# Relation-aware graph attention with time bias, residual and row normalisation

A Trainium2 kernel in raw Bass, and a series of changes to it. Each change is traced through the code, then its result is given.

The kernel walks over all 128-row tiles in a software pipeline: each engine runs `step(q, loop)`, which handles tile q for attention, tile q + 9 for scores and tile q + 12 for preparation, with a `Fori` over pairs of batches. Tensor transposes x, multiplies the lower triangle of the scores in float32r hi and lo parts, transposes blocks for the upper triangle, and multiplies the probabilities by x. Scalar makes the hi copies of xT, ax and pT, the slope terms and the exponentials; Vector makes the scaled rows, the lo parts of xT and pT, the masked scores with their row minimum, the residual and the row moments; Pool makes masks, the hi part of x and the lo parts of x and ax, and applies the normalisation; the sync queue moves the tiles. Buffers are mostly double-buffered, and counting semaphores order every handover, with a multiple of the loop variable added to the waited count. A flag computed from the extreme row minima sends inputs the fast path cannot treat to a slower general path.

## The inputs

The reference program's inputs, by name, type and shape:

~~~text
x: float32 [16, 1024, 256]
adj: int32 [16, 1024, 1024]
L0_gnn_a_rel: float32 [5, 256]
L0_gnn_t_rel: float32 [5, 64]
L0_gnn_time_w: float32 [64]
~~~

## The kernel

This version passes the check below.

~~~python
import math
from contextlib import ExitStack
import concourse.bass as bass
from concourse import mybir
ALU = mybir.AluOpType
ACT = mybir.ActivationFunctionType
AX_X = mybir.AxisListType.X
F32 = mybir.dt.float32
F32R = mybir.dt.float32r
BF16 = mybir.dt.bfloat16
I32 = mybir.dt.int32
P = 128
BANK = 512
NEG = -9.0e15
SLOPE = 0.2
EPS = 1e-5
MASKED = 2.0 ** 80
SUSPECT = 2.0 ** 78
ROUND = 1.5 * 2.0 ** 23
TWO_PI_HI = 6.28125
TWO_PI_MID = float.fromhex("0x1.fb4p-10")
TWO_PI_LO = 2.0 * math.pi - TWO_PI_HI - TWO_PI_MID
RSQRT_MAGIC = float(0x5F3759DF)
NEWTON_STEPS = 3
NEWTON_OPS = 3 + 3 * NEWTON_STEPS
SETS = [
    [[(1, 0, 2), (0, 0, 1)], [(2, 0, 3)]],
    [[(3, 0, 4)]],
    [[(4, 0, 3)]],
    [[(4, 3, 2)], [(5, 0, 3)]],
    [[(5, 3, 3)], [(6, 0, 4)]],
    [[(6, 4, 3)]],
    [[(7, 0, 4)]],
    [[(7, 4, 4)]],
]
GROUPS = sum(len(s) for s in SETS)
GROUPS_BEFORE = [sum(len(s) for s in SETS[:k]) for k in range(len(SETS))]
GROUPS_TO_ROW = [max(n + 1 for n, g in enumerate(sum(SETS, [])) if any(r == row for r, _, _ in g)) for row in range(8)]
ADJ_SLOTS = 4
PREP = 12
SCORES = 9
PAIR = 16
def triangle(row):
    return (2, 0)[row] if row < 2 else row * (row + 1) // 2
def relation_attention(nc: bass.Bass, x: bass.AP, adj: bass.AP, a_rel: bass.AP, t_rel: bass.AP, time_w: bass.AP,
                       out: bass.AP):
    B, N, D = x.shape
    R, T = t_rel.shape
    TILES = N // P
    ALL = B * TILES
    DC = D // P
    HALVES = N // BANK
    PER = BANK // P
    BLOCKS = triangle(TILES)
    assert TILES == len(SETS) and PAIR == 2 * TILES and ALL % PAIR == 0
    with ExitStack() as ctx:
        def sb(name, shape, dt=F32):
            return ctx.enter_context(nc.sbuf_tensor(name, shape, dt))
        def psum(name, shape):
            return ctx.enter_context(nc.psum_tensor(name, shape, F32))
        def sem(name):
            return ctx.enter_context(nc.semaphore(name))
        ident = sb("ident", [P, P])
        ones = sb("ones", [P, P])
        a_cols = sb("a_cols", [P, DC, R])
        neg_a = sb("neg_a", [P, DC, P])
        w_col = sb("w_col", [T, 1])
        t_cols = sb("t_cols", [T, R])
        phase = sb("phase", [T, 4, R])
        c_all = sb("c_all", [P, R])
        neg_c = sb("neg_c", [P, 2])
        x_rows = sb("x_rows", [P, PAIR, D])
        x_hi = sb("x_hi", [P, 2, TILES, D], F32R)
        x_lo = sb("x_lo", [P, 2, TILES, D], F32R)
        xT_hi = sb("xT_hi", [P, 2, DC, N], F32R)
        xT_lo = sb("xT_lo", [P, 2, DC, N], F32R)
        ax = sb("ax", [P, 2, DC, P])
        ax_hi = sb("ax_hi", [P, TILES, DC, P], F32R)
        ax_lo = sb("ax_lo", [P, TILES, DC, P], F32R)
        slope = sb("slope", [P, 2, BANK])
        scores = sb("scores", [P, 2, BLOCKS, P])
        adj_rows = sb("adj_rows", [P, ADJ_SLOTS, N], I32)
        mask = sb("mask", [P, 2, N], BF16)
        probs = sb("probs", [P, 2, N])
        pT_hi = sb("pT_hi", [P, 2, TILES, P], F32R)
        pT_lo = sb("pT_lo", [P, 2, TILES, P], F32R)
        y = sb("y", [P, 2, TILES, D])
        lows = sb("lows", [P, PAIR, 2])
        low = sb("low", [P, PAIR])
        sums = sb("sums", [P, PAIR])
        inv = sb("inv", [P, PAIR])
        stats = sb("stats", [P, PAIR, 6])
        moments = sb("moments", [P, 2, TILES, 2])
        rstd = sb("rstd", [P, 2, TILES])
        shift = sb("shift", [P, 2, TILES])
        newton = sb("newton", [P, TILES])
        extremes = sb("extremes", [P, 2, TILES])
        suspect = sb("suspect", [P, 4])
        flag = sb("flag", [1, 1], I32)
        ps_scores = psum("ps_scores", [P, 2, BANK])
        ps_sT = psum("ps_sT", [P, N])
        ps_pT = psum("ps_pT", [P, TILES, P])
        ps_o = psum("ps_o", [P, D])
        ps_x = psum("ps_x", [P, DC, P])
        g_x = x_rows[:, 0:TILES, :]
        g_xT = scores[:, 0, 0:2 * TILES, :].rearrange("p (k c) i -> p k (c i)", k=DC)
        g_ax = scores[:, 0, 2 * TILES:2 * TILES + R * DC, :].rearrange("p (r k) i -> p r k i", r=R)
        g_biased = scores[:, 1, 0:TILES, :].rearrange("p c i -> p (c i)")
        g_leaky = scores[:, 1, TILES:2 * TILES, :].rearrange("p c i -> p (c i)")
        g_pT = scores[:, 1, 2 * TILES:3 * TILES, :]
        g_alpha = probs[:, 0, :]
        g_adj = adj_rows[:, 0, :]
        g_is_rel = adj_rows[:, 1, :]
        g_y = y[:, 0, 0, :]
        g_out = y[:, 0, 1, :]
        params_loaded = sem("params_loaded")
        ident_zero = sem("ident_zero")
        ident_ready = sem("ident_ready")
        setup_step = sem("setup_step")
        angles_ready = sem("angles_ready")
        cosines_ready = sem("cosines_ready")
        time_terms_ready = sem("time_terms_ready")
        c_summed = sem("c_summed")
        c_ready = sem("c_ready")
        x_loaded = [sem(f"x_loaded_{k}") for k in range(PAIR // 2)]
        adj_loaded = [sem(f"adj_loaded_{k}") for k in range(ADJ_SLOTS)]
        out_stored = [sem(f"out_stored_{k}") for k in range(2)]
        mask_ready = sem("mask_ready")
        x_hi_ready = sem("x_hi_ready")
        x_lo_ready = sem("x_lo_ready")
        xT_ready = sem("xT_ready")
        xT_hi_ready = sem("xT_hi_ready")
        xT_lo_ready = sem("xT_lo_ready")
        ax_ready = sem("ax_ready")
        ax_hi_ready = sem("ax_hi_ready")
        ax_lo_ready = sem("ax_lo_ready")
        group_multiplied = sem("group_multiplied")
        slope_ready = sem("slope_ready")
        group_stored = sem("group_stored")
        sT_ready = sem("sT_ready")
        masked_part = sem("masked_part")
        low_ready = sem("low_ready")
        probs_ready = sem("probs_ready")
        pT_ready = sem("pT_ready")
        pT_hi_ready = sem("pT_hi_ready")
        pT_lo_ready = sem("pT_lo_ready")
        o_ready = sem("o_ready")
        inv_ready = sem("inv_ready")
        y_ready = sem("y_ready")
        stats_ready = sem("stats_ready")
        moments_ready = sem("moments_ready")
        extremes_step = sem("extremes_step")
        norm_step = sem("norm_step")
        norm_ready = sem("norm_ready")
        applied = sem("applied")
        suspect_step = sem("suspect_step")
        suspect_ready = sem("suspect_ready")
        suspects_summed = sem("suspects_summed")
        flag_ready = sem("flag_ready")
        g_x_loaded = sem("g_x_loaded")
        g_adj_loaded = sem("g_adj_loaded")
        g_stored = sem("g_stored")
        g_xT_ready = sem("g_xT_ready")
        g_xT_copied = sem("g_xT_copied")
        g_ax_ready = sem("g_ax_ready")
        g_scores_ready = sem("g_scores_ready")
        g_biased_ready = sem("g_biased_ready")
        g_cleared = sem("g_cleared")
        g_is_rel_ready = sem("g_is_rel_ready")
        g_leaky_ready = sem("g_leaky_ready")
        g_selected = sem("g_selected")
        g_peak = sem("g_peak")
        g_low_ready = sem("g_low_ready")
        g_probs_ready = sem("g_probs_ready")
        g_pT_ready = sem("g_pT_ready")
        g_pT_copied = sem("g_pT_copied")
        g_o_ready = sem("g_o_ready")
        g_inv_ready = sem("g_inv_ready")
        g_y_ready = sem("g_y_ready")
        g_stats_ready = sem("g_stats_ready")
        g_moments_ready = sem("g_moments_ready")
        g_rstd_step = sem("g_rstd_step")
        g_normed = sem("g_normed")
        x_blocks = x.rearrange("b (t p) d -> p (b t) d", p=P)
        out_blocks = out.rearrange("b (t p) d -> p (b t) d", p=P)
        adj_tiles = adj.rearrange("b (t p) j -> p (b t) j", p=P)
        def until(engine, semaphore, count, loop, per_pair):
            if loop is not None:
                engine.wait_ge(semaphore, loop * per_pair + count)
            elif count > 0:
                engine.wait_ge(semaphore, count)
        def until_all(engine, loop, *needs):
            if loop is None:
                for semaphore, count, per_pair in needs:
                    until(engine, semaphore, count, loop, per_pair)
                return
            values = [engine.to_reg(loop * per_pair + count) for _, count, per_pair in needs]
            engine.wait_ge(ident_ready, 1)
            for (semaphore, _, _), value in zip(needs, values):
                engine.wait_ge(semaphore, value)
        def steps(engine, step, first, last):
            for q in range(first, PAIR):
                step(q, None)
            with engine.Fori(1, ALL // PAIR - 1) as pair:
                for q in range(PAIR):
                    step(q, pair)
            for q in range(ALL - PAIR, last):
                step(q, None)
        def present(index, loop):
            return loop is not None or 0 <= index < ALL
        block = ctx.enter_context(nc.Block())
        @block.sync
        def _(sp):
            def at(index, loop, size):
                return bass.ds(loop * PAIR + index, size) if loop is not None else slice(index, index + size)
            def load_params():
                with nc.allow_non_contiguous_dma(reason="a few hundred words of parameters, once"):
                    for k in range(DC):
                        sp.dma_start(a_cols[:, k, :], a_rel[:, k * P:(k + 1) * P].rearrange("r d -> d r")).then_inc(params_loaded, 16)
                    sp.dma_start(t_cols[:], t_rel.rearrange("r t -> t r")).then_inc(params_loaded, 16)
                    sp.dma_start(w_col[:], time_w.rearrange("(t a) -> t a", a=1)).then_inc(params_loaded, 16)
            def step(q, loop):
                g = q + PREP + 2
                if g % 2 == 0 and present(g, loop):
                    until(sp, y_ready, g + 2 - PAIR, loop, PAIR)
                    sp.dma_start(x_rows[:, g % PAIR:g % PAIR + 2, :], x_blocks[:, at(g, loop, 2), :]).then_inc(x_loaded[g % PAIR // 2], 16)
                j = q + 5
                if present(j, loop):
                    until(sp, mask_ready, j - ADJ_SLOTS + 1, loop, PAIR)
                    sp.dma_start(adj_rows[:, j % ADJ_SLOTS, :], adj_tiles[:, at(j, loop, 1), :].rearrange("p a j -> p (a j)")).then_inc(adj_loaded[j % ADJ_SLOTS], 16)
                if q % TILES == 6 and present(q - TILES, loop):
                    done = q - 6 - TILES
                    until(sp, applied, done + TILES, loop, PAIR)
                    sp.dma_start(out_blocks[:, at(done, loop, TILES), :], y[:, done // TILES % 2, :, :]).then_inc(out_stored[done // TILES % 2], 16)
            def general():
                with sp.Fori(0, B) as b:
                    sp.dma_start(g_x, x_blocks[:, bass.ds(b * TILES, TILES), :]).then_inc(g_x_loaded, 16)
                    with sp.Fori(0, TILES) as t:
                        sp.dma_start(g_adj, adj_tiles[:, bass.ds(b * TILES + t, 1), :].rearrange("p a j -> p (a j)")).then_inc(g_adj_loaded, 16)
                        sp.wait_ge(g_normed, b * TILES + t + 1)
                        sp.dma_start(out_blocks[:, bass.ds(b * TILES + t, 1), :].rearrange("p a d -> p (a d)"), g_out).then_inc(g_stored, 16)
                sp.wait_ge(g_stored, 16 * ALL)
            for q in range(-PREP - 2, -PREP):
                step(q, None)
            load_params()
            steps(sp, step, -PREP, ALL + TILES - 1)
            for stored in out_stored:
                sp.wait_ge(stored, 8 * B)
            sp.wait_ge(flag_ready, 1)
            with sp.If(sp.value_load(flag[0:1, 0:1]) != 0):
                general()
        @block.gpsimd
        def _(pool):
            pool.memset(ident[:], 0.0).then_inc(ident_zero, 1)
            pool.wait_ge(ident_zero, 1)
            pool.affine_select(out=ident[:], in_=ident[:], compare_op=ALU.not_equal, fill=1.0, base=0,
                               pattern=[[-1, P]], channel_multiplier=1).then_inc(ident_ready, 1)
            def make_mask(j, loop):
                until_all(pool, loop, (adj_loaded[j % ADJ_SLOTS], 16 * (j // ADJ_SLOTS + 1), 16 * PAIR // ADJ_SLOTS), (low_ready, j - 1, PAIR))
                pool.tensor_scalar(mask[:, j % 2, :], adj_rows[:, j % ADJ_SLOTS, :], -1.0, -MASKED, ALU.add, ALU.mult).then_inc(mask_ready, 1)
            def split_x(g, loop):
                half, c = g // TILES % 2, g % TILES
                until_all(pool, loop, (x_loaded[g % PAIR // 2], 16 * (g // PAIR + 1), 16),
                          (o_ready, (g // TILES - 1) * TILES, PAIR))
                pool.tensor_scalar(x_hi[:, half, c, :], x_rows[:, g % PAIR, :], 1.0, 1.0, ALU.mult, ALU.mult).then_inc(x_hi_ready, 1)
                until(pool, x_hi_ready, g + 1, loop, PAIR)
                pool.tensor_tensor(x_lo[:, half, c, :], x_rows[:, g % PAIR, :], x_hi[:, half, c, :].bitcast(F32),
                                   ALU.subtract).then_inc(x_lo_ready, 1)
            def split_ax(g, loop):
                until(pool, ax_hi_ready, g + 1, loop, PAIR)
                pool.tensor_tensor(ax_lo[:, g % TILES, :, :], ax[:, g % 2, :, :], ax_hi[:, g % TILES, :, :].bitcast(F32),
                                   ALU.subtract).then_inc(ax_lo_ready, 1)
            def apply_norm(g, loop):
                half, c = g // TILES % 2, g % TILES
                until_all(pool, loop, (norm_ready, g // TILES + 1, 2))
                pool.tensor_scalar(y[:, half, c, :], y[:, half, c, :], rstd[:, half, c:c + 1], shift[:, half, c:c + 1],
                                   ALU.mult, ALU.add).then_inc(applied, 1)
            def step(q, loop):
                if present(q + 2, loop):
                    make_mask(q + 2, loop)
                if present(q + PREP, loop):
                    split_ax(q + PREP, loop)
                if present(q + TILES, loop):
                    split_x(q + TILES, loop)
                if 1 <= q % TILES <= 4:
                    for g in range(2):
                        g += q - q % TILES - TILES + 2 * (q % TILES - 1)
                        if present(g, loop):
                            apply_norm(g, loop)
            steps(pool, step, -PREP, ALL + TILES - 1)
        @block.scalar
        def _(act):
            act.wait_ge(angles_ready, 1)
            act.activation(phase[:, 1, :], phase[:, 0, :], ACT.Sin).then_inc(cosines_ready, 1)
            def copy_pT(q, loop):
                for h in range(HALVES):
                    until(act, pT_ready, 2 * q + h + 1, loop, 2 * PAIR)
                    if h == 0:
                        until(act, o_ready, q - 1, loop, PAIR)
                    act.activation(pT_hi[:, q % 2, h * PER:(h + 1) * PER, :], ps_pT[:, h * PER:(h + 1) * PER, :],
                                   ACT.Copy).then_inc(pT_hi_ready, 1)
            def slopes(s, loop):
                for k, group in enumerate(SETS[s % TILES]):
                    n = s // TILES * GROUPS + GROUPS_BEFORE[s % TILES] + k
                    width = P * sum(count for _, _, count in group)
                    until(act, group_multiplied, n + 1, loop, 2 * GROUPS)
                    until(act, group_stored, n - 1, loop, 2 * GROUPS)
                    act.activation(slope[:, n % 2, 0:width], ps_scores[:, n % 2, 0:width], ACT.Identity,
                                   bias=neg_c[:, 1:2], scale=SLOPE).then_inc(slope_ready, 1)
            def copy_xT(g, loop):
                until(act, xT_ready, g + 1, loop, PAIR)
                until(act, group_multiplied, (g // TILES - 1) * GROUPS, loop, 2 * GROUPS)
                c = g % TILES * P
                act.activation(xT_hi[:, g // TILES % 2, :, c:c + P], ps_x[:], ACT.Copy).then_inc(xT_hi_ready, 1)
            def exponentials(q, loop):
                until(act, low_ready, q + 1, loop, PAIR)
                act.activation(probs[:, q % 2, :], probs[:, q % 2, :], ACT.Exp, bias=low[:, q % PAIR:q % PAIR + 1],
                               scale=-1.0, accum_out=sums[:, q % PAIR:q % PAIR + 1]).then_inc(probs_ready, 1)
            def copy_ax(g, loop):
                until(act, ax_ready, g + 1, loop, PAIR)
                until(act, group_multiplied, (g // TILES - 1) * GROUPS + GROUPS_TO_ROW[g % TILES], loop, 2 * GROUPS)
                act.activation(ax_hi[:, g % TILES, :, :], ax[:, g % 2, :, :], ACT.Copy).then_inc(ax_hi_ready, 1)
            def step(q, loop):
                if present(q, loop):
                    copy_pT(q, loop)
                if present(q + PREP, loop):
                    copy_xT(q + PREP, loop)
                if present(q + 1, loop):
                    exponentials(q + 1, loop)
                if present(q + PREP, loop):
                    copy_ax(q + PREP, loop)
                if q == -SCORES:
                    act.wait_ge(c_ready, 3)
                if present(q + SCORES, loop):
                    slopes(q + SCORES, loop)
            def general():
                with act.Fori(0, B) as b:
                    for k in range(DC):
                        for h in range(HALVES):
                            act.wait_ge(g_xT_ready, b * (DC * HALVES) + (k * HALVES + h + 1))
                            act.activation(g_xT[:, k, h * BANK:(h + 1) * BANK],
                                           ps_pT[:, h * PER:(h + 1) * PER, :].rearrange("p c i -> p (c i)"),
                                           ACT.Copy).then_inc(g_xT_copied, 1)
                    with act.Fori(0, TILES) as t:
                        g = b * TILES + t
                        for r in range(R):
                            act.wait_ge(g_scores_ready, g * R + (r + 1))
                            if r > 0:
                                act.wait_ge(g_leaky_ready, g * R + r)
                            act.activation(g_biased, ps_sT[:], ACT.Identity, bias=c_all[:, r:r + 1]).then_inc(g_biased_ready, 1)
                        act.wait_ge(g_low_ready, g + 1)
                        act.activation(g_alpha, g_alpha, ACT.Exp, bias=low[:, 0:1], accum_out=sums[:, 0:1]).then_inc(g_probs_ready, 1)
                        act.wait_ge(g_pT_ready, g + 1)
                        act.activation(g_pT, ps_pT[:], ACT.Copy).then_inc(g_pT_copied, 1)
            steps(act, step, -PREP, ALL)
            act.wait_ge(flag_ready, 1)
            with act.If(act.value_load(flag[0:1, 0:1]) != 0):
                general()
        @block.vector
        def _(dve):
            def newton_rsqrt(after, result, value, tmp):
                after(dve.tensor_scalar(value, value, EPS, None, ALU.add))
                after(dve.tensor_scalar(result.bitcast(I32), value.bitcast(I32), 1, None, ALU.logical_shift_right))
                after(dve.tensor_scalar(result.bitcast(I32), result.bitcast(I32), -1.0, RSQRT_MAGIC, ALU.mult, ALU.add))
                for _ in range(NEWTON_STEPS):
                    after(dve.tensor_tensor(tmp, result, result, ALU.mult))
                    after(dve.scalar_tensor_tensor(out=tmp, in0=tmp, scalar=-0.5, in1=value, op0=ALU.mult, op1=ALU.mult))
                    after(dve.scalar_tensor_tensor(out=result, in0=tmp, scalar=1.5, in1=result, op0=ALU.add, op1=ALU.mult))
            def parameters():
                dve.memset(ones[:], 1.0).then_inc(setup_step, 1)
                dve.memset(extremes[:], 0.0).then_inc(setup_step, 1)
                for r in range(R):
                    dve.memset(phase[:, 2, r:r + 1], float(r + 1)).then_inc(setup_step, 1)
                count = R + 2
                dve.wait_ge(setup_step, count)
                dve.wait_ge(params_loaded, 16 * (DC + 2))
                def after(instruction):
                    nonlocal count
                    count += 1
                    instruction.then_inc(setup_step, 1)
                    dve.wait_ge(setup_step, count)
                for k in range(DC):
                    after(dve.tensor_scalar(neg_a[:, k, :], ones[:], a_cols[:, k, 0:1], -1.0, ALU.mult, ALU.mult))
                angle, turns = phase[:, 0, :], phase[:, 1, :]
                after(dve.tensor_scalar(angle, phase[:, 2, :], w_col[:, 0:1], None, ALU.mult))
                after(dve.tensor_scalar(turns, angle, 1.0 / (2.0 * math.pi), ROUND, ALU.mult, ALU.add))
                after(dve.tensor_scalar(turns, turns, -ROUND, None, ALU.add))
                for part in (TWO_PI_HI, TWO_PI_MID, TWO_PI_LO):
                    after(dve.scalar_tensor_tensor(out=angle, in0=turns, scalar=-part, in1=angle, op0=ALU.mult, op1=ALU.add))
                after(dve.scalar_tensor_tensor(out=angle, in0=angle, scalar=-1.0, in1=angle, op0=ALU.mult, op1=ALU.max))
                dve.tensor_scalar(angle, angle, -1.0, math.pi / 2, ALU.mult, ALU.add).then_inc(angles_ready, 1)
            def time_terms():
                dve.wait_ge(cosines_ready, 1)
                dve.tensor_tensor(phase[:, 3, :], phase[:, 1, :], t_cols[:], ALU.mult).then_inc(time_terms_ready, 1)
                dve.wait_ge(c_summed, 1)
                dve.tensor_copy(c_all[:], ps_o[:, 0:R]).then_inc(c_ready, 1)
                dve.wait_ge(c_ready, 1)
                dve.tensor_scalar(neg_c[:, 0:1], c_all[:, 0:1], -1.0, None, ALU.mult).then_inc(c_ready, 1)
                dve.tensor_scalar(neg_c[:, 1:2], c_all[:, 0:1], -SLOPE, None, ALU.mult).then_inc(c_ready, 1)
                dve.wait_ge(c_ready, 3)
            def lower_pT(q, loop):
                for h in range(HALVES):
                    c = slice(h * PER, (h + 1) * PER)
                    until(dve, pT_hi_ready, 2 * q + h + 1, loop, 2 * PAIR)
                    dve.tensor_tensor(pT_lo[:, q % 2, c, :], ps_pT[:, c, :], pT_hi[:, q % 2, c, :].bitcast(F32),
                                      ALU.subtract).then_inc(pT_lo_ready, 1)
            def mask_scores(q, loop):
                t, slot = q % TILES, q % PAIR
                split = (t + 1) * P
                until_all(dve, loop, (mask_ready, q + 1, PAIR), (group_stored, (q // TILES + 1) * GROUPS, 2 * GROUPS),
                          (pT_ready, 2 * q - 2, 2 * PAIR))
                own = scores[:, q // TILES % 2, triangle(t):triangle(t) + t + 1, :].rearrange("p c i -> p (c i)")
                first = dve.tensor_tensor_reduce(out=probs[:, q % 2, 0:split], in0=own, in1=mask[:, q % 2, 0:split],
                                                 scale=1.0, scalar=3.0e38, op0=ALU.add, op1=ALU.min,
                                                 accum_out=lows[:, slot, 0:1] if t < TILES - 1 else low[:, slot:slot + 1])
                if t == TILES - 1:
                    first.then_inc(low_ready, 1)
                    return
                until_all(dve, loop, (sT_ready, q // TILES * (TILES - 1) + t + 1, 2 * (TILES - 1)))
                dve.tensor_tensor_reduce(out=probs[:, q % 2, split:N], in0=ps_sT[:, split:N], in1=mask[:, q % 2, split:N],
                                         scale=1.0, scalar=3.0e38, op0=ALU.add, op1=ALU.min,
                                         accum_out=lows[:, slot, 1:2]).then_inc(masked_part, 1)
                until(dve, masked_part, q // TILES * (TILES - 1) + t + 1, loop, 2 * (TILES - 1))
                dve.tensor_tensor(low[:, slot:slot + 1], lows[:, slot, 0:1], lows[:, slot, 1:2], ALU.min).then_inc(low_ready, 1)
            def store_scores(s, loop):
                for k, group in enumerate(SETS[s % TILES]):
                    n = s // TILES * GROUPS + GROUPS_BEFORE[s % TILES] + k
                    row, column, _ = group[0]
                    count = sum(count for _, _, count in group)
                    place = triangle(row) + column
                    until(dve, slope_ready, n + 1, loop, 2 * GROUPS)
                    dve.scalar_tensor_tensor(out=scores[:, s // TILES % 2, place:place + count, :].rearrange("p c i -> p (c i)"),
                                             in0=ps_scores[:, n % 2, 0:count * P], scalar=neg_c[:, 0:1],
                                             in1=slope[:, n % 2, 0:count * P], op0=ALU.add, op1=ALU.min).then_inc(group_stored, 1)
            def scale_x(g, loop):
                c = g % TILES * P
                until(dve, xT_hi_ready, g + 1, loop, PAIR)
                until(dve, ax_lo_ready, g - 1, loop, PAIR)
                dve.tensor_tensor(ax[:, g % 2, :, :], ps_x[:], neg_a[:], ALU.mult).then_inc(ax_ready, 1)
                dve.tensor_tensor(xT_lo[:, g // TILES % 2, :, c:c + P], ps_x[:],
                                  xT_hi[:, g // TILES % 2, :, c:c + P].bitcast(F32), ALU.subtract).then_inc(xT_lo_ready, 1)
            def residual(q, loop):
                half, t, slot = q // TILES % 2, q % TILES, q % PAIR
                until(dve, probs_ready, q + 1, loop, PAIR)
                dve.reciprocal(inv[:, slot:slot + 1], sums[:, slot:slot + 1]).then_inc(inv_ready, 1)
                until(dve, inv_ready, q + 1, loop, PAIR)
                until(dve, o_ready, q + 1, loop, PAIR)
                if t == 0:
                    until(dve, out_stored[half], 16 * (q // PAIR), loop, 16)
                dve.scalar_tensor_tensor(out=y[:, half, t, :], in0=ps_o[:], scalar=inv[:, slot:slot + 1],
                                         in1=x_rows[:, slot, :], op0=ALU.mult, op1=ALU.add).then_inc(y_ready, 1)
            def row_moments(q, loop):
                half, t, slot = q // TILES % 2, q % TILES, q % PAIR
                until(dve, y_ready, q + 1, loop, PAIR)
                dve.bn_stats(stats[:, slot, :], y[:, half, t, :]).then_inc(stats_ready, 1)
                until_all(dve, loop, (stats_ready, q + 1, PAIR))
                dve.bn_aggr(moments[:, half, t, :], stats[:, slot, :]).then_inc(moments_ready, 1)
            def normalisers(n, loop):
                half = n % 2
                until(dve, moments_ready, (n + 1) * TILES, loop, PAIR)
                done = n * (NEWTON_OPS + 1)
                def after(instruction):
                    nonlocal done
                    done += 1
                    instruction.then_inc(norm_step, 1)
                    until(dve, norm_step, done, loop, 2 * (NEWTON_OPS + 1))
                newton_rsqrt(after, rstd[:, half, :], moments[:, half, :, 1], newton[:])
                after(dve.scalar_tensor_tensor(out=shift[:, half, :], in0=moments[:, half, :, 0], scalar=-1.0,
                                               in1=rstd[:, half, :], op0=ALU.mult, op1=ALU.mult))
                for k, op in enumerate((ALU.min, ALU.max)):
                    until(dve, extremes_step, 2 * n + k, loop, 4)
                    dve.tensor_tensor(extremes[:, k, :], extremes[:, k, :], low[:, half * TILES:(half + 1) * TILES],
                                      op).then_inc(extremes_step, 1)
                dve.engine_nop().then_inc(norm_ready, 1)
            def step(q, loop):
                if q == -SCORES - 1:
                    time_terms()
                if present(q + 1, loop):
                    mask_scores(q + 1, loop)
                if present(q, loop):
                    lower_pT(q, loop)
                if present(q + PREP, loop):
                    scale_x(q + PREP, loop)
                if present(q - 1, loop):
                    residual(q - 1, loop)
                    row_moments(q - 1, loop)
                if present(q + SCORES, loop):
                    store_scores(q + SCORES, loop)
                if q % TILES == 0 and present(q - TILES, loop):
                    normalisers(q // TILES - 1, loop)
            def raise_flag():
                dve.wait_ge(extremes_step, 2 * B)
                dve.tensor_reduce(suspect[:, 0:1], extremes[:, 0, :], AX_X, ALU.min).then_inc(suspect_step, 1)
                dve.tensor_reduce(suspect[:, 1:2], extremes[:, 1, :], AX_X, ALU.max).then_inc(suspect_step, 1)
                dve.wait_ge(suspect_step, 2)
                dve.tensor_scalar(suspect[:, 0:1], suspect[:, 0:1], -1.0, None, ALU.mult).then_inc(suspect_step, 1)
                dve.wait_ge(suspect_step, 3)
                dve.tensor_tensor(suspect[:, 2:3], suspect[:, 0:1], suspect[:, 1:2], ALU.max).then_inc(suspect_step, 1)
                dve.wait_ge(suspect_step, 4)
                dve.tensor_scalar(suspect[:, 3:4], suspect[:, 2:3], SUSPECT, None, ALU.is_ge).then_inc(suspect_ready, 1)
                dve.wait_ge(suspects_summed, 1)
                dve.tensor_copy(flag[:], ps_x[0:1, 0, 0:1]).then_inc(flag_ready, 1)
            def general():
                with dve.Fori(0, B) as b:
                    with dve.Fori(0, TILES) as t:
                        g = b * TILES + t
                        dve.wait_ge(g_xT_copied, b * (DC * HALVES) + DC * HALVES)
                        for r in range(R):
                            for k in range(DC):
                                last = dve.tensor_scalar(g_ax[:, r, k, :], g_xT[:, k, bass.ds(t * P, P)], a_cols[:, k, r:r + 1],
                                                         None, ALU.mult)
                        last.then_inc(g_ax_ready, 1)
                        dve.memset(g_alpha, NEG).then_inc(g_cleared, 1)
                        dve.wait_ge(g_cleared, g + 1)
                        dve.wait_ge(g_adj_loaded, g * 16 + 16)
                        for r in range(R):
                            if r > 0:
                                dve.wait_ge(g_selected, g * R + r)
                            dve.tensor_scalar(g_is_rel, g_adj, float(r + 1), None, ALU.is_equal).then_inc(g_is_rel_ready, 1)
                            dve.wait_ge(g_biased_ready, g * R + (r + 1))
                            dve.scalar_tensor_tensor(out=g_leaky, in0=g_biased, scalar=SLOPE, in1=g_biased,
                                                     op0=ALU.mult, op1=ALU.max).then_inc(g_leaky_ready, 1)
                            dve.wait_ge(ident_ready, 1)
                            dve.wait_ge(g_leaky_ready, g * R + (r + 1))
                            dve.wait_ge(g_is_rel_ready, g * R + (r + 1))
                            dve.copy_predicated(g_alpha, g_is_rel, g_leaky).then_inc(g_selected, 1)
                        dve.wait_ge(g_selected, g * R + R)
                        dve.tensor_reduce(inv[:, 0:1], g_alpha, AX_X, ALU.max).then_inc(g_peak, 1)
                        dve.wait_ge(g_peak, g + 1)
                        dve.tensor_scalar(low[:, 0:1], inv[:, 0:1], -1.0, None, ALU.mult).then_inc(g_low_ready, 1)
                        dve.wait_ge(g_probs_ready, g + 1)
                        dve.reciprocal(inv[:, 1:2], sums[:, 0:1]).then_inc(g_inv_ready, 1)
                        dve.wait_ge(g_inv_ready, g + 1)
                        dve.wait_ge(g_o_ready, g + 1)
                        dve.scalar_tensor_tensor(out=g_y, in0=ps_o[:], scalar=inv[:, 1:2],
                                                 in1=g_x[:, bass.ds(t, 1), :].rearrange("p a d -> p (a d)"),
                                                 op0=ALU.mult, op1=ALU.add).then_inc(g_y_ready, 1)
                        dve.wait_ge(g_y_ready, g + 1)
                        dve.bn_stats(stats[:, 0, :], g_y).then_inc(g_stats_ready, 1)
                        dve.wait_ge(ident_ready, 1)
                        dve.wait_ge(g_stats_ready, g + 1)
                        dve.bn_aggr(moments[:, 0, 0, :], stats[:, 0, :]).then_inc(g_moments_ready, 1)
                        dve.wait_ge(g_moments_ready, g + 1)
                        done = 0
                        def after(instruction):
                            nonlocal done
                            done += 1
                            instruction.then_inc(g_rstd_step, 1)
                            dve.wait_ge(g_rstd_step, g * NEWTON_OPS + done)
                        newton_rsqrt(after, rstd[:, 0, 0:1], moments[:, 0, 0, 1:2], newton[:, 0:1])
                        dve.tensor_scalar(g_out, g_y, moments[:, 0, 0, 0:1], rstd[:, 0, 0:1], ALU.subtract, ALU.mult).then_inc(g_normed, 1)
                        dve.wait_ge(g_stored, g * 16 + 16)
            parameters()
            steps(dve, step, -PREP, ALL + 1)
            raise_flag()
            dve.wait_ge(flag_ready, 1)
            with dve.If(dve.value_load(flag[0:1, 0:1]) != 0):
                for stored in out_stored:
                    dve.wait_ge(stored, 8 * B)
                general()
        @block.tensor
        def _(pe):
            pe.wait_ge(ident_ready, 1)
            def transpose_probs(q, loop):
                until(pe, probs_ready, q + 1, loop, PAIR)
                for h in range(HALVES):
                    until(pe, pT_lo_ready, 2 * q - 1 + h, loop, 2 * PAIR)
                    for c in range(h * PER, (h + 1) * PER):
                        last = pe.transpose(ps_pT[:, c, :], probs[:, q % 2, c * P:(c + 1) * P], ident[:])
                    last.then_inc(pT_ready, 1)
            def transpose_scores(q, loop):
                t = q % TILES
                if t == TILES - 1:
                    return
                until(pe, group_stored, (q // TILES + 1) * GROUPS, loop, 2 * GROUPS)
                until(pe, low_ready, q, loop, PAIR)
                for c in range(t + 1, TILES):
                    last = pe.transpose(ps_sT[:, c * P:(c + 1) * P], scores[:, q // TILES % 2, triangle(c) + t, :], ident[:])
                last.then_inc(sT_ready, 1)
            def multiply_scores(s, loop):
                batch, half = s // TILES, s // TILES % 2
                for k, group in enumerate(SETS[s % TILES]):
                    n = batch * GROUPS + GROUPS_BEFORE[s % TILES] + k
                    row = max(row for row, _, _ in group)
                    until(pe, xT_lo_ready, batch * TILES + row + 1, loop, PAIR)
                    until(pe, ax_lo_ready, batch * TILES + row + 1, loop, PAIR)
                    until(pe, group_stored, n - 1, loop, 2 * GROUPS)
                    place = 0
                    for row, column, count in group:
                        width = max(count, 2) * P
                        target = ps_scores[:, n % 2, place * P:place * P + width]
                        columns = slice(column * P, column * P + width)
                        for d in range(DC):
                            for m, (left, right) in enumerate(((ax_hi, xT_hi), (ax_hi, xT_lo), (ax_lo, xT_hi))):
                                last = pe.matmul(target, left[:, row, d, :], right[:, half, d, columns],
                                                 start=(d == 0 and m == 0), stop=(d == DC - 1 and m == 2))
                        place += count
                    last.then_inc(group_multiplied, 1)
            def transpose_x(g, loop):
                until(pe, x_loaded[g % PAIR // 2], 16 * (g // PAIR + 1), loop, 16)
                until(pe, xT_lo_ready, g, loop, PAIR)
                for d in range(DC):
                    last = pe.transpose(ps_x[:, d, :], x_rows[:, g % PAIR, d * P:(d + 1) * P], ident[:])
                last.then_inc(xT_ready, 1)
            def attend(q, loop):
                half = q // TILES % 2
                until(pe, x_lo_ready, (q // TILES + 1) * TILES, loop, PAIR)
                until(pe, y_ready, q, loop, PAIR)
                for c in range(TILES):
                    if c % PER == 0:
                        until(pe, pT_lo_ready, 2 * q + c // PER + 1, loop, 2 * PAIR)
                    for m, (left, right) in enumerate(((pT_hi, x_hi), (pT_hi, x_lo), (pT_lo, x_hi))):
                        last = pe.matmul(ps_o[:], left[:, q % 2, c, :], right[:, half, c, :],
                                         start=(c == 0 and m == 0), stop=(c == TILES - 1 and m == 2))
                last.then_inc(o_ready, 1)
            def step(q, loop):
                if q == -SCORES - 1:
                    pe.wait_ge(time_terms_ready, 1)
                    pe.matmul(ps_o[:, 0:R], ones[0:T, :], phase[:, 3, :], start=True, stop=True).then_inc(c_summed, 1)
                if present(q + 1, loop):
                    transpose_scores(q + 1, loop)
                if present(q, loop):
                    transpose_probs(q, loop)
                if present(q + PREP, loop):
                    transpose_x(q + PREP, loop)
                if present(q - 1, loop):
                    attend(q - 1, loop)
                if present(q + SCORES, loop):
                    multiply_scores(q + SCORES, loop)
            def general():
                with pe.Fori(0, B) as b:
                    pe.wait_ge(g_x_loaded, b * 16 + 16)
                    for k in range(DC):
                        for h in range(HALVES):
                            if k + h > 0:
                                pe.wait_ge(g_xT_copied, b * (DC * HALVES) + (k * HALVES + h))
                            for c in range(h * PER, (h + 1) * PER):
                                last = pe.transpose(ps_pT[:, c, :], g_x[:, c, k * P:(k + 1) * P], ident[:])
                            last.then_inc(g_xT_ready, 1)
                    with pe.Fori(0, TILES) as t:
                        g = b * TILES + t
                        pe.wait_ge(g_ax_ready, g + 1)
                        for r in range(R):
                            if r > 0:
                                pe.wait_ge(g_biased_ready, g * R + r)
                            for h in range(HALVES):
                                for k in range(DC):
                                    last = pe.matmul(ps_sT[:, h * BANK:(h + 1) * BANK], g_ax[:, r, k, :],
                                                     g_xT[:, k, h * BANK:(h + 1) * BANK], start=(k == 0), stop=(k == DC - 1))
                            last.then_inc(g_scores_ready, 1)
                        pe.wait_ge(g_probs_ready, g + 1)
                        for c in range(TILES):
                            last = pe.transpose(ps_pT[:, c, :], g_alpha[:, c * P:(c + 1) * P], ident[:])
                        last.then_inc(g_pT_ready, 1)
                        pe.wait_ge(g_pT_copied, g + 1)
                        for c in range(TILES):
                            last = pe.matmul(ps_o[:], g_pT[:, c, :], g_x[:, c, :], start=(c == 0), stop=(c == TILES - 1))
                        last.then_inc(g_o_ready, 1)
            steps(pe, step, -PREP, ALL + 1)
            pe.wait_ge(suspect_ready, 1)
            pe.matmul(ps_x[0:1, 0, 0:1], suspect[:, 3:4], ones[:, 0:1], start=True, stop=True).then_inc(suspects_summed, 1)
            pe.wait_ge(flag_ready, 1)
            with pe.If(pe.value_load(flag[0:1, 0:1]) != 0):
                general()
_INS = ["x", "adj", "L0_gnn_a_rel", "L0_gnn_t_rel", "L0_gnn_time_w"]
def kernel(**inputs):
    import numpy as _np
    import concourse.bacc as _bacc
    from concourse import mybir as _mybir
    from concourse.bass_utils import run_bass_kernel_spmd as _run
    nc = _bacc.Bacc("TRN2", target_bir_lowering=False, num_devices=1)
    arrays, args = {}, []
    for name in _INS:
        a = _np.ascontiguousarray(inputs[name])
        arrays[f"in_{name}_dram"] = a
        args.append(nc.dram_tensor(f"in_{name}_dram", a.shape, _mybir.dt.from_np(a.dtype), kind="ExternalInput").ap())
    shape = tuple(inputs["x"].shape)
    args.append(nc.dram_tensor("out_0_dram", shape, _mybir.dt.float32, kind="ExternalOutput").ap())
    relation_attention(nc, *args)
    r = _run(nc, [arrays], core_ids=[0])
    return r.results[0]["out_0_dram"]
~~~

## The check

Each version is built for the chip and then run in the instruction-level simulator with its race detector on. The run must end, and the outputs must be finite and agree with the reference within bounds. A version can fail by a data race (a PSUM bank conflict among them), a semaphore race, a deadlock, NaN or inf, wrong values, a read of memory that it has not written, or a refusal by the build. The simulator fills memory that was never written with NaN and refuses most reads of bytes that still belong to an earlier tile.

## Change 1, to the kernel above

This one passes the check and is taken as given; a later change starts from it.

~~~diff
--- before.py
+++ after.py
@@ -24,7 +24,7 @@
 NEWTON_STEPS = 3
 NEWTON_OPS = 3 + 3 * NEWTON_STEPS
 SETS = [
-    [[(1, 0, 2), (0, 0, 1)], [(2, 0, 3)]],
+    [[(0, 0, 1), (1, 0, 2)], [(2, 0, 3)]],
     [[(3, 0, 4)]],
     [[(4, 0, 3)]],
     [[(4, 3, 2)], [(5, 0, 3)]],
@@ -41,7 +41,7 @@
 SCORES = 9
 PAIR = 16
 def triangle(row):
-    return (2, 0)[row] if row < 2 else row * (row + 1) // 2
+    return row * (row + 1) // 2
 def relation_attention(nc: bass.Bass, x: bass.AP, adj: bass.AP, a_rel: bass.AP, t_rel: bass.AP, time_w: bass.AP,
                        out: bass.AP):
     B, N, D = x.shape
@@ -262,7 +262,7 @@
                 half, c = g // TILES % 2, g % TILES
                 until_all(pool, loop, (x_loaded[g % PAIR // 2], 16 * (g // PAIR + 1), 16),
                           (o_ready, (g // TILES - 1) * TILES, PAIR))
-                pool.tensor_scalar(x_hi[:, half, c, :], x_rows[:, g % PAIR, :], 1.0, 1.0, ALU.mult, ALU.mult).then_inc(x_hi_ready, 1)
+                pool.tensor_copy(x_hi[:, half, c, :], x_rows[:, g % PAIR, :]).then_inc(x_hi_ready, 1)
                 until(pool, x_hi_ready, g + 1, loop, PAIR)
                 pool.tensor_tensor(x_lo[:, half, c, :], x_rows[:, g % PAIR, :], x_hi[:, half, c, :].bitcast(F32),
                                    ALU.subtract).then_inc(x_lo_ready, 1)
@@ -278,10 +278,10 @@
             def step(q, loop):
                 if present(q + 2, loop):
                     make_mask(q + 2, loop)
+                if present(q + TILES, loop):
+                    split_x(q + TILES, loop)
                 if present(q + PREP, loop):
                     split_ax(q + PREP, loop)
-                if present(q + TILES, loop):
-                    split_x(q + TILES, loop)
                 if 1 <= q % TILES <= 4:
                     for g in range(2):
                         g += q - q % TILES - TILES + 2 * (q % TILES - 1)
@@ -292,6 +292,7 @@
         def _(act):
             act.wait_ge(angles_ready, 1)
             act.activation(phase[:, 1, :], phase[:, 0, :], ACT.Sin).then_inc(cosines_ready, 1)
+            act.wait_ge(c_ready, 3)
             def copy_pT(q, loop):
                 for h in range(HALVES):
                     until(act, pT_ready, 2 * q + h + 1, loop, 2 * PAIR)
@@ -323,16 +324,14 @@
             def step(q, loop):
                 if present(q, loop):
                     copy_pT(q, loop)
+                if present(q + SCORES, loop):
+                    slopes(q + SCORES, loop)
                 if present(q + PREP, loop):
                     copy_xT(q + PREP, loop)
                 if present(q + 1, loop):
                     exponentials(q + 1, loop)
                 if present(q + PREP, loop):
                     copy_ax(q + PREP, loop)
-                if q == -SCORES:
-                    act.wait_ge(c_ready, 3)
-                if present(q + SCORES, loop):
-                    slopes(q + SCORES, loop)
             def general():
                 with act.Fori(0, B) as b:
                     for k in range(DC):
@@ -389,7 +388,6 @@
                     after(dve.scalar_tensor_tensor(out=angle, in0=turns, scalar=-part, in1=angle, op0=ALU.mult, op1=ALU.add))
                 after(dve.scalar_tensor_tensor(out=angle, in0=angle, scalar=-1.0, in1=angle, op0=ALU.mult, op1=ALU.max))
                 dve.tensor_scalar(angle, angle, -1.0, math.pi / 2, ALU.mult, ALU.add).then_inc(angles_ready, 1)
-            def time_terms():
                 dve.wait_ge(cosines_ready, 1)
                 dve.tensor_tensor(phase[:, 3, :], phase[:, 1, :], t_cols[:], ALU.mult).then_inc(time_terms_ready, 1)
                 dve.wait_ge(c_summed, 1)
@@ -473,19 +471,18 @@
                                       op).then_inc(extremes_step, 1)
                 dve.engine_nop().then_inc(norm_ready, 1)
             def step(q, loop):
-                if q == -SCORES - 1:
-                    time_terms()
+                if present(q - 1, loop):
+                    residual(q - 1, loop)
+                if present(q, loop):
+                    lower_pT(q, loop)
                 if present(q + 1, loop):
                     mask_scores(q + 1, loop)
-                if present(q, loop):
-                    lower_pT(q, loop)
+                if present(q + SCORES, loop):
+                    store_scores(q + SCORES, loop)
                 if present(q + PREP, loop):
                     scale_x(q + PREP, loop)
                 if present(q - 1, loop):
-                    residual(q - 1, loop)
                     row_moments(q - 1, loop)
-                if present(q + SCORES, loop):
-                    store_scores(q + SCORES, loop)
                 if q % TILES == 0 and present(q - TILES, loop):
                     normalisers(q // TILES - 1, loop)
             def raise_flag():
@@ -560,6 +557,9 @@
                 general()
         @block.tensor
         def _(pe):
+            pe.wait_ge(setup_step, 1)
+            pe.wait_ge(time_terms_ready, 1)
+            pe.matmul(ps_o[:, 0:R], ones[0:T, :], phase[:, 3, :], start=True, stop=True).then_inc(c_summed, 1)
             pe.wait_ge(ident_ready, 1)
             def transpose_probs(q, loop):
                 until(pe, probs_ready, q + 1, loop, PAIR)
@@ -581,15 +581,14 @@
                 batch, half = s // TILES, s // TILES % 2
                 for k, group in enumerate(SETS[s % TILES]):
                     n = batch * GROUPS + GROUPS_BEFORE[s % TILES] + k
-                    row = max(row for row, _, _ in group)
+                    row = group[-1][0]
                     until(pe, xT_lo_ready, batch * TILES + row + 1, loop, PAIR)
                     until(pe, ax_lo_ready, batch * TILES + row + 1, loop, PAIR)
                     until(pe, group_stored, n - 1, loop, 2 * GROUPS)
                     place = 0
                     for row, column, count in group:
-                        width = max(count, 2) * P
-                        target = ps_scores[:, n % 2, place * P:place * P + width]
-                        columns = slice(column * P, column * P + width)
+                        target = ps_scores[:, n % 2, place * P:(place + count) * P]
+                        columns = slice(column * P, (column + count) * P)
                         for d in range(DC):
                             for m, (left, right) in enumerate(((ax_hi, xT_hi), (ax_hi, xT_lo), (ax_lo, xT_hi))):
                                 last = pe.matmul(target, left[:, row, d, :], right[:, half, d, columns],
~~~

## Change 2, on top of change 1

~~~diff
--- before.py
+++ after.py
@@ -581,14 +581,15 @@
                 batch, half = s // TILES, s // TILES % 2
                 for k, group in enumerate(SETS[s % TILES]):
                     n = batch * GROUPS + GROUPS_BEFORE[s % TILES] + k
-                    row = group[-1][0]
+                    row = max(row for row, _, _ in group)
                     until(pe, xT_lo_ready, batch * TILES + row + 1, loop, PAIR)
                     until(pe, ax_lo_ready, batch * TILES + row + 1, loop, PAIR)
                     until(pe, group_stored, n - 1, loop, 2 * GROUPS)
                     place = 0
                     for row, column, count in group:
-                        target = ps_scores[:, n % 2, place * P:(place + count) * P]
-                        columns = slice(column * P, (column + count) * P)
+                        width = max(count, 2) * P
+                        target = ps_scores[:, n % 2, place * P:place * P + width]
+                        columns = slice(column * P, column * P + width)
                         for d in range(DC):
                             for m, (left, right) in enumerate(((ax_hi, xT_hi), (ax_hi, xT_lo), (ax_lo, xT_hi))):
                                 last = pe.matmul(target, left[:, row, d, :], right[:, half, d, columns],
@@ -613,19 +614,16 @@
                                          start=(c == 0 and m == 0), stop=(c == TILES - 1 and m == 2))
                 last.then_inc(o_ready, 1)
             def step(q, loop):
-                if q == -SCORES - 1:
-                    pe.wait_ge(time_terms_ready, 1)
-                    pe.matmul(ps_o[:, 0:R], ones[0:T, :], phase[:, 3, :], start=True, stop=True).then_inc(c_summed, 1)
+                if present(q, loop):
+                    transpose_probs(q, loop)
                 if present(q + 1, loop):
                     transpose_scores(q + 1, loop)
-                if present(q, loop):
-                    transpose_probs(q, loop)
+                if present(q + SCORES, loop):
+                    multiply_scores(q + SCORES, loop)
                 if present(q + PREP, loop):
                     transpose_x(q + PREP, loop)
-                if present(q - 1, loop):
-                    attend(q - 1, loop)
-                if present(q + SCORES, loop):
-                    multiply_scores(q + SCORES, loop)
+                if present(q, loop):
+                    attend(q, loop)
             def general():
                 with pe.Fori(0, B) as b:
                     pe.wait_ge(g_x_loaded, b * 16 + 16)
@@ -655,7 +653,7 @@
                         for c in range(TILES):
                             last = pe.matmul(ps_o[:], g_pT[:, c, :], g_x[:, c, :], start=(c == 0), stop=(c == TILES - 1))
                         last.then_inc(g_o_ready, 1)
-            steps(pe, step, -PREP, ALL + 1)
+            steps(pe, step, -PREP, ALL)
             pe.wait_ge(suspect_ready, 1)
             pe.matmul(ps_x[0:1, 0, 0:1], suspect[:, 3:4], ones[:, 0:1], start=True, stop=True).then_inc(suspects_summed, 1)
             pe.wait_ge(flag_ready, 1)
~~~

The change reorders the Tensor step, runs attend on tile q instead of q - 1, drops the in-step time-term matmul, and makes one-block score matmuls two blocks wide. Two things are to be checked: whether attend(q)'s waits on y_ready and pT_lo_ready are met by Vector work not waiting on that attend, and whether row 0's second block in ps_scores ends up holding only row 1's scores.

In Vector's step q, `residual(q - 1)` stands first and raises `y_ready` to q; its `o_ready` wait of q is met by `attend(q - 1)` in Tensor's previous step. `lower_pT(q)` is second and raises `pT_lo_ready` to 2q + 2 after `copy_pT(q)`, which heads Scalar's step and waits for `transpose_probs(q)`, now first in Tensor's step. Of Tensor's work, Vector's step q - 1 needs nothing later than step q - 1. Both counts therefore arrive without `attend(q)`.

The group `[(0, 0, 1), (1, 0, 2)]` gives row 0 `ps_scores` columns 0 to 255 and row 1, at `place` 1, columns 128 to 383. `row` is 1, so xT tile 1, which row 0's wider read touches, is awaited. Row 0's matmuls come first, and the Trainium skill's page "TensorE: Matmul & The Clock Gate" has matmuls complete in program order. Row 1 opens with `start=True`, which by the Trainium skill's page "PSUM — Partial Sum Buffer" clears status bits, not data, and overwrites. Columns 128 to 255 hold row 1 alone; 0 to 127 keep row 0.

Verdict: it passes the check.

Result: the version passed the check.

## Change 3, to the kernel above

~~~diff
--- before.py
+++ after.py
@@ -41,7 +41,7 @@
 SCORES = 9
 PAIR = 16
 def triangle(row):
-    return (2, 0)[row] if row < 2 else row * (row + 1) // 2
+    return row * (row + 1) // 2
 def relation_attention(nc: bass.Bass, x: bass.AP, adj: bass.AP, a_rel: bass.AP, t_rel: bass.AP, time_w: bass.AP,
                        out: bass.AP):
     B, N, D = x.shape
@@ -262,7 +262,7 @@
                 half, c = g // TILES % 2, g % TILES
                 until_all(pool, loop, (x_loaded[g % PAIR // 2], 16 * (g // PAIR + 1), 16),
                           (o_ready, (g // TILES - 1) * TILES, PAIR))
-                pool.tensor_scalar(x_hi[:, half, c, :], x_rows[:, g % PAIR, :], 1.0, 1.0, ALU.mult, ALU.mult).then_inc(x_hi_ready, 1)
+                pool.tensor_copy(x_hi[:, half, c, :], x_rows[:, g % PAIR, :]).then_inc(x_hi_ready, 1)
                 until(pool, x_hi_ready, g + 1, loop, PAIR)
                 pool.tensor_tensor(x_lo[:, half, c, :], x_rows[:, g % PAIR, :], x_hi[:, half, c, :].bitcast(F32),
                                    ALU.subtract).then_inc(x_lo_ready, 1)
~~~

The change makes triangle(row) the plain triangular number for every row, and fills x_hi with a Pool tensor_copy instead of a multiplication by one. Two things are to be checked: whether tensor_copy leaves x_hi rounded to float32r so that x_lo holds the remainder, and whether the blocks store_scores writes for the group holding rows 1 and 0 are those mask_scores and transpose_scores read through triangle.

`x_hi` is allocated as `F32R`, and multiplying by 1.0 leaves a value alone, so the rounding comes from writing that tile, which `tensor_copy` also does. `x_lo` subtracts `x_hi[:, half, c, :].bitcast(F32)` after `x_hi_ready` g + 1, so it holds the remainder of what was stored.

`SETS[0]` begins with `[(1, 0, 2), (0, 0, 1)]`, and `store_scores` takes `row` 1 from `group[0]` and a count of 3. `triangle(1)` is now 1, so this store writes blocks 1 to 3 of `scores`. The next group, `[(2, 0, 3)]`, has `triangle(2)` = 3 and writes blocks 3 to 5. Both stores stand in Vector's step -9. The second waits for `slope_ready` 2 alone; `slopes` and `multiply_scores` for n = 1 ask `group_stored` for 0, and `until` emits no wait for 0. Block 3 is written twice with no semaphore ordering the two: a data race.

Row 0's scores also land in block 3 while `mask_scores(0)` reads block 0. That is a second fault, but the read stands in step -1, so the two stores meet first.

Verdict: it fails with a data race.

Result: the version failed with a data race.

~~~text
RaceCondition: Single-core race (core 0)
WRITE(scores) without proper synchronization with prior op WRITE(scores) which is DVE instruction #30, but this WRITE is only synchronized with DVE instructions through #28.
Prior Instruction I-2219 : DVE TensorScalarPtr wait:S[slope_ready]>=1 out=[dt.float32@scores_set+128:[[9216, 128], [1, 384]]] in=[dt.float32@ps_scores_set:[[1024, 128], [1, 384]], dt.float32@neg_c_set:[[2, 128], [1, 1]], dt.float32@slope_set:[[1024, 128], [1, 384]]] op0=AluOpType.add reverse0=False op1=AluOpType.min reverse1=False apply_transpose=False is_tensor_scalar_addr=False is_scalar_tensor_tensor=True is_tensor_tensor_scan=False negate_second_output=False  update:S[group_stored]++1
[cut]
~~~

## Change 4, on top of change 2

~~~diff
--- before.py
+++ after.py
@@ -581,15 +581,14 @@
                 batch, half = s // TILES, s // TILES % 2
                 for k, group in enumerate(SETS[s % TILES]):
                     n = batch * GROUPS + GROUPS_BEFORE[s % TILES] + k
-                    row = max(row for row, _, _ in group)
+                    row = group[-1][0]
                     until(pe, xT_lo_ready, batch * TILES + row + 1, loop, PAIR)
                     until(pe, ax_lo_ready, batch * TILES + row + 1, loop, PAIR)
                     until(pe, group_stored, n - 1, loop, 2 * GROUPS)
                     place = 0
                     for row, column, count in group:
-                        width = max(count, 2) * P
-                        target = ps_scores[:, n % 2, place * P:place * P + width]
-                        columns = slice(column * P, column * P + width)
+                        target = ps_scores[:, n % 2, place * P:(place + count) * P]
+                        columns = slice(column * P, (column + count) * P)
                         for d in range(DC):
                             for m, (left, right) in enumerate(((ax_hi, xT_hi), (ax_hi, xT_lo), (ax_lo, xT_hi))):
                                 last = pe.matmul(target, left[:, row, d, :], right[:, half, d, columns],
~~~

The change takes the awaited row from a group's last entry instead of its maximum and gives each score matmul exactly its entry's width, with no two-block minimum. Two things are to be checked: whether group[-1][0] covers every ax and xT tile the group's matmuls read, and whether the narrowed targets together write every ps_scores column that slopes and store_scores read.

Only the group `[(0, 0, 1), (1, 0, 2)]` has two entries, and its `group[-1][0]` is 1, so Tensor waits for `xT_lo_ready` and `ax_lo_ready` at `batch * TILES` + 2. Its matmuls read ax rows 0 and 1 and xT tiles 0 and 1. Each other group has one entry, whose last tile, column + count - 1, never exceeds its row: (4, 3, 2) ends at 4, (6, 4, 3) at 6, (7, 4, 4) at 7. `scale_x` writes `xT_lo` after `xT_hi_ready`, and `split_ax` writes `ax_lo` after `ax_hi_ready`, so the two counts cover the hi parts as well.

Row 0 writes `ps_scores` columns 0 to 127 and row 1, at `place` 1, columns 128 to 383. `slopes` and `store_scores` both read 3 * 128 = 384 columns. A one-entry group writes and reads the same count * P columns. Row 1's `start=True` falls after row 0's last matmul, and by the Trainium skill's page "PSUM — Partial Sum Buffer" it clears status bits and not data, so row 0's columns stay.

Verdict: it passes the check.

Result: the version passed the check.
